# Rework of the gate preparation, the statistics and norm schedule, and the feed-forward weight load in the prologue

A Trainium2 kernel in raw Bass, reviewed for correctness before it was run.

## The reference

~~~python
import numpy as np
import jax
import jax.numpy as jnp
def _softmax(x, axis=-1):
    return jax.nn.softmax(x, axis=axis)
def _gelu(x):
    return jax.nn.gelu(x, approximate=True)
def _silu(x):
    return jax.nn.silu(x)
def _sigmoid(x):
    return jax.nn.sigmoid(x)
def _layernorm(x, axis=-1, eps=1e-05):
    m = jnp.mean(x, axis=axis, keepdims=True)
    v = jnp.var(x, axis=axis, keepdims=True)
    return (x - m) / jnp.sqrt(v + eps)
def _scatter_add(tgt, idx, src, axis=0):
    return tgt.at[idx].add(src)
def _segment_sum(src, seg, n):
    return jax.ops.segment_sum(src, seg, n)
kernel_name = 'mk_adaln_d1_jaxref_r8_b7d60c'
def setup_inputs(seed: int=0):
    np.random.seed(seed)
    _w = jnp.asarray
    def _L0_attn_setup():
        import jax, jax.numpy as jnp
        import numpy as np
        B, T, HID = (1, 256, 256)
        H = 16
        D = HID // H
        EPS = 1e-05
        def _layer_norm(x, eps=1e-05):
            mu = jnp.mean(x, axis=-1, keepdims=True)
            var = jnp.mean((x - mu) ** 2, axis=-1, keepdims=True)
            return (x - mu) * jax.lax.rsqrt(var + eps)
        def _feature_map(x, gamma, beta):
            return _layer_norm(x * gamma + beta)
        key = jax.random.key(seed)
        ks = jax.random.split(key, 8)
        s = HID ** (-0.5)
        return {'hidden_states': jax.random.normal(ks[0], (B, T, HID), jnp.float32), 'Wq': jax.random.normal(ks[1], (HID, HID), jnp.float32) * s, 'Wk': jax.random.normal(ks[2], (HID, HID), jnp.float32) * s, 'Wv': jax.random.normal(ks[3], (HID, HID), jnp.float32) * s, 'Wo': jax.random.normal(ks[4], (HID, HID), jnp.float32) * s, 'gamma': 1.0 + 0.1 * jax.random.normal(ks[5], (D,), jnp.float32), 'beta': 0.1 * jax.random.normal(ks[6], (D,), jnp.float32)}
    _L0_attn_in = _L0_attn_setup()
    def _L0_ffn_setup():
        import jax, jax.numpy as jnp
        import numpy as np
        DIM_IN = 256
        DIM_HIDDEN = 1024
        key = jax.random.key(seed)
        k_x, k_g, k_u, k_d = jax.random.split(key, 4)
        s_in = 1.0 / np.sqrt(DIM_IN)
        s_hid = 1.0 / np.sqrt(DIM_HIDDEN)
        x = jax.random.normal(k_x, (4, 256, DIM_IN), dtype=jnp.float32)
        w_gate = jax.random.uniform(k_g, (DIM_HIDDEN, DIM_IN), jnp.float32, -s_in, s_in)
        w_up = jax.random.uniform(k_u, (DIM_HIDDEN, DIM_IN), jnp.float32, -s_in, s_in)
        w_down = jax.random.uniform(k_d, (DIM_IN, DIM_HIDDEN), jnp.float32, -s_hid, s_hid)
        return {'x': x, 'w_gate': w_gate, 'w_up': w_up, 'w_down': w_down}
    _L0_ffn_in = _L0_ffn_setup()
    _L0_c = _w((lambda *s: np.random.randn(*s).astype(np.float32) * 0.05)(4, 256))
    _L0_wmod = _w((lambda *s: np.random.randn(*s).astype(np.float32) * 0.05)(256, 6 * 256) * 256 ** (-0.5))
    _d = {'L0_attn_hidden_states': _L0_attn_in['hidden_states'], 'L0_attn_Wq': _L0_attn_in['Wq'], 'L0_attn_Wk': _L0_attn_in['Wk'], 'L0_attn_Wv': _L0_attn_in['Wv'], 'L0_attn_Wo': _L0_attn_in['Wo'], 'L0_attn_gamma': _L0_attn_in['gamma'], 'L0_attn_beta': _L0_attn_in['beta'], 'L0_ffn_w_gate': _L0_ffn_in['w_gate'], 'L0_ffn_w_up': _L0_ffn_in['w_up'], 'L0_ffn_w_down': _L0_ffn_in['w_down'], 'L0_c': _L0_c, 'L0_wmod': _L0_wmod}
    _x0 = _d['L0_attn_hidden_states']
    _d['L0_attn_hidden_states'] = jax.random.normal(jax.random.fold_in(jax.random.key(seed), 1), (4, 1024, 256), dtype=_x0.dtype)
    del _x0
    return _d
def reference(L0_attn_hidden_states, L0_attn_Wq, L0_attn_Wk, L0_attn_Wv, L0_attn_Wo, L0_attn_gamma, L0_attn_beta, L0_ffn_w_gate, L0_ffn_w_up, L0_ffn_w_down, L0_c, L0_wmod):
    def _L0_attn_ref(hidden_states, Wq, Wk, Wv, Wo, gamma, beta):
        import jax, jax.numpy as jnp
        import numpy as np
        B, T, HID = (1, 256, 256)
        H = 16
        D = HID // H
        EPS = 1e-05
        def _layer_norm(x, eps=1e-05):
            mu = jnp.mean(x, axis=-1, keepdims=True)
            var = jnp.mean((x - mu) ** 2, axis=-1, keepdims=True)
            return (x - mu) * jax.lax.rsqrt(var + eps)
        def _feature_map(x, gamma, beta):
            return _layer_norm(x * gamma + beta)
        b, t, _ = hidden_states.shape
        q = (hidden_states @ Wq.T).reshape(b, t, H, D)
        k = (hidden_states @ Wk.T).reshape(b, t, H, D)
        v = (hidden_states @ Wv.T).reshape(b, t, H, D)
        q = _feature_map(q, gamma, beta)
        k = _feature_map(k, gamma, beta)
        q = q * D ** (-0.5)
        attn = jnp.einsum('bqhd,bkhd->bhqk', q, k) ** 2
        mask = jnp.tril(jnp.ones((t, t), dtype=bool))
        attn = jnp.where(mask, attn, 0.0)
        o = jnp.einsum('bhqk,bkhd->bqhd', attn, v)
        z = jnp.sum(attn, axis=-1)
        o = o / (jnp.swapaxes(z, 1, 2)[..., None] + EPS)
        o = o.reshape(b, t, H * D)
        return o @ Wo.T
    def _L0_ffn_ref(x, w_gate, w_up, w_down):
        import jax, jax.numpy as jnp
        import numpy as np
        DIM_IN = 256
        DIM_HIDDEN = 1024
        gate = jnp.einsum('bsd,hd->bsh', x, w_gate)
        up = jnp.einsum('bsd,hd->bsh', x, w_up)
        gated = jax.nn.silu(gate) * up
        return jnp.einsum('bsh,dh->bsd', gated, w_down)
    x = L0_attn_hidden_states
    mod = (_silu(L0_c) @ L0_wmod).reshape(L0_c.shape[0], 6, 1, -1)
    sa, ca, ga, sb, cb, gb = (mod[:, 0], mod[:, 1], mod[:, 2], mod[:, 3], mod[:, 4], mod[:, 5])
    ga = (2 * (ga >= 0) - 1) * jnp.maximum(jnp.abs(ga), 0.25)
    gb = (2 * (gb >= 0) - 1) * jnp.maximum(jnp.abs(gb), 0.25)
    h = _layernorm(x, axis=-1) * (1 + ca) + sa
    x = x + ga * _L0_attn_ref(h, L0_attn_Wq, L0_attn_Wk, L0_attn_Wv, L0_attn_Wo, L0_attn_gamma, L0_attn_beta)
    h = _layernorm(x, axis=-1) * (1 + cb) + sb
    x = x + gb * _L0_ffn_ref(h, L0_ffn_w_gate, L0_ffn_w_up, L0_ffn_w_down)
    return x
_drawn_inputs = setup_inputs
def setup_inputs(seed=0):
    import zlib
    import numpy as np
    out = dict(_drawn_inputs(seed))
    spreads = {}
    factors = {}
    for name, (base, spread) in spreads.items():
        noise = np.random.default_rng([zlib.crc32(name.encode()), seed]).standard_normal(out[name].shape)
        drawn = base * np.exp(spread * noise) if base else spread * noise
        out[name] = jnp.asarray(drawn.astype(out[name].dtype))
    for name, factor in factors.items():
        out[name] = (out[name] * factor).astype(out[name].dtype)
    return out
~~~

## The kernel before

This version passed the check below.

Parts that the change does not touch are left out, as marked.

~~~python
import numpy as np
import concourse.bass as bass
from concourse import mybir
from concourse.alu_op_type import AluOpType as ALU
P = 128
BATCH, SEQ, HID = 4, 1024, 256
HEADS, D = 16, 16
FFN = 1024
LN_EPS = 1e-5
ATT_EPS = 1e-5
KT = HID // P
TILES = BATCH * SEQ // P
TPB = SEQ // P
R = D - 1
NF = R * (R + 1) // 2
PARTS = 3
DV = D + 1
PAIRS = HEADS // 2
HALF = HEADS // 2
MT = FFN // P
ST = 4
SUPERS = TILES // ST
# ... lines 23 to 55 left out
def build(nc, x, w_q, w_k, w_v_t, w_o_t, gamma, beta, w_gate_t, w_up_t, w_down_t, c_t, w_mod, const32, const16, out):
# ... lines 57 to 59 left out
    ACT = mybir.ActivationFunctionType
    AX = mybir.AxisListType
    ctx = ExitStack()
    with ctx:
        def sb(name, shape, dt=F32):
            return ctx.enter_context(nc.sbuf_tensor(name, [P] + shape, dt))
        def ps(name, shape, dt=F32):
            return ctx.enter_context(nc.psum_tensor(name, [P] + shape, dt))
        def sem(name):
            return ctx.enter_context(nc.semaphore(name))
# ... lines 70 to 95 left out
        q16, k16 = sb("q16", [HEADS, 4, D], F16), sb("k16", [HEADS, 4, D], F16)
        vp = sb("vp", [2, HEADS, PARTS, DV], BF16)
        qT, kT = sb("qT", [PAIRS, P], F16), sb("kT", [PAIRS, P], F16)
        fk, fk_hi, fk_lo = sb("fk", [HEADS, P]), sb("fk_hi", [HEADS, P], F16), sb("fk_lo", [HEADS, P], F16)
        at, at_hi, at_lo = sb("at", [HEADS, P]), sb("at_hi", [HEADS, P], F16), sb("at_lo", [HEADS, P], F16)
        fq, fq_hi, fq_lo = sb("fq", [HEADS, P]), sb("fq_hi", [HEADS, P], F16), sb("fq_lo", [HEADS, P], F16)
        state = sb("state", [HEADS, DV])
        ms_r = sb("ms_r", [HEADS, DV])
        v_r1 = ms_r[:, :, 0:D]
        ms = sb("ms", [2, PARTS, HEADS, DV], BF16)
        den, rden, o_n = sb("den", [HEADS]), sb("rden", [HEADS]), sb("o_n", [HEADS, D])
        oT_hi, oT_lo = sb("oT_hi", [KT, P], F32R), sb("oT_lo", [KT, P], F32R)
        yg = sb("yg", [HID])
        h2_hi1, h2_lo1 = sb("h2_hi1", [KT, ST * P], F32R), sb("h2_lo1", [KT, ST * P], F32R)
        h2_hi = [wvo_hi[:, :, :, :].rearrange("p i k n -> p i (k n)"), h2_hi1[:, :, :]]
        h2_lo = [wvo_lo[:, :, :, :].rearrange("p i k n -> p i (k n)"), h2_lo1[:, :, :]]
        g_hi, g_lo = wqk_hi, wqk_lo
        w_in = fq[:, :, :].rearrange("p (i k a) n -> p i k (a n)", i=4, k=KT)
        gu, bet_bc = at[:, 0, :], at[:, 1, :]
        bias_r, bias_p = at[:, 2, :], at_hi[:, 0:3, :].bitcast(BF16)
        silu_cb = at[:, HALF:HEADS, :].rearrange("p (k b) n -> p k b n", k=KT)
        gtmp = [t[:, :, :].rearrange("p h n -> p (h n)") for t in (at, fq)]
        xn2 = raw[:, 0:ST * HID].rearrange("p (i n) -> p i n", i=ST)
        h2 = raw[:, ST * HID:2 * ST * HID].rearrange("p (k n) -> p k n", k=KT)
        sg = fq[:, 0:HALF, :].rearrange("p (k i) n -> p k (i n)", k=2)
        g = fq[:, HALF:HEADS, :].rearrange("p (k i) n -> p k (i n)", k=2)
        yb = fk[:, 0:HALF, :].rearrange("p (i k) n -> p i (k n)", i=ST)
        ob = fk[:, HALF:HEADS, :].rearrange("p (i k) n -> p i (k n)", i=ST)
        big = [ps("big0", [1024]), ps("big1", [1024])]
        acc = ps("acc", [2, 512])
        c0, c1 = ps("c0", [512]), ps("c1", [512])
        c2 = acc[:, 1, :]
        acc_h = acc[:, 0, 0:HEADS * DV].rearrange("p (h d) -> p h d", h=HEADS)
        c2_h = acc[:, 1, 0:HEADS * DV].rearrange("p (h d) -> p h d", h=HEADS)
        ld_small, ld_mod1, ld_mod2, ld_qk, ld_vo, ld_x0, ld_x, ld_ffn = (
            sem(n) for n in ("ld_small", "ld_mod1", "ld_mod2", "ld_qk", "ld_vo", "ld_x0", "ld_x", "ld_ffn"))
        pr = {n: sem("pr_" + n) for n in (
            "gu", "betbc", "siluc", "silucb", "mods", "gates", "wqk", "bias", "modt", "g1", "g2", "gfin", "wqkhi",
            "bp1", "br1", "bp2", "bp3", "rows0", "rows", "sel0", "sel", "vp0", "vp", "wvohi", "wvolo", "wqklo", "keep0", "keep",
            "fkpad", "gabs", "tick", "bn", "root")}
        nr = {n: sem("nr_" + n) for n in ("m", "mean", "d", "d2", "v", "a", "ae", "s", "y", "t", "u", "r")}
        names = ("xn", "xT", "hT", "h_hi", "h_split", "qk", "v", "sq",
                 "ss", "ra", "rs", "ry0", "rt0", "rt1", "ry", "qn", "q_hi", "k_hi", "q_lo", "k_lo", "v1", "vr1", "v2", "v3",
# ... lines 139 to 144 left out
        fb = {n: sem("f_" + n) for n in (
            "wfh", "wfl", "xn2", "hTp", "h2", "h2hi", "h2lo",
            "gate", "up", "sg", "g", "ghi", "glo", "down0", "down", "yb", "ob", "stored")}
        block = ctx.enter_context(nc.Block())
        @block.sync
        def _(sp):
            sp.dma_start(silu_c[:, :, :], c_t.rearrange("(k p) b -> p k b", p=P)).then_inc(ld_small, 16)
            sp.dma_start(c32[:, :], const32).then_inc(ld_small, 16)
            sp.dma_start(c16[:, :], const16).then_inc(ld_small, 16)
            sp.dma_start(gam[:, :], gamma).then_inc(ld_small, 16)
            sp.dma_start(bet[:, :], beta).then_inc(ld_small, 16)
            mod = w_mod.rearrange("(k p) n -> p k n", p=P)
            sp.dma_start(wmod[:, :, 0:2 * HID], mod[:, :, 0:2 * HID]).then_inc(ld_mod1, 16)
            for b in range(BATCH):
                sp.dma_start(xs[:, TPB * b:TPB * (b + 1), :],
                             x[SEQ * b:SEQ * (b + 1), :].rearrange("(t p) d -> p t d", p=P)).then_inc(ld_x if b else ld_x0, 16)
                if b == 0:
                    for i, w in enumerate((w_q, w_k, w_v_t, w_o_t)):
                        sp.dma_start(w_in[:, i, :, :], w.rearrange("(k p) n -> p k n", p=P)).then_inc(
                            ld_qk if i < 2 else ld_vo, 16)
                    sp.dma_start(wmod[:, :, 2 * HID:], mod[:, :, 2 * HID:]).then_inc(ld_mod2, 16)
            sp.wait_ge(pr["mods"], 2)
            sp.wait_ge(pr["gates"], 2)
            for i, (w, k) in enumerate(((w_gate_t, KT), (w_up_t, KT), (w_down_t, MT))):
                wait(sp, fb["wfl"], i)
                sp.dma_start(raw.rearrange("p (k n) -> p k n", k=k), w.rearrange("(k p) n -> p k n", p=P)).then_inc(ld_ffn, 16)
            with sp.Fori(0, SUPERS) as t:
                sp.wait_ge(fb["ob"], t + 1)
                sp.dma_start(out[bass.ds(t * ST * P, ST * P), :].rearrange("(t p) d -> p t d", p=P),
                             ob[:, :, :]).then_inc(fb["stored"], 16)
            sp.wait_ge(fb["stored"], 16 * SUPERS)
        def split_product(out_ap, a_hi, a_lo, b_hi, b_lo, ktiles, first=True, last=True):
            mm = None
            for k in range(ktiles):
                for i, (a, b) in enumerate(((a_hi, b_hi), (a_lo, b_hi), (a_hi, b_lo))):
                    mm = nc.tensor.matmul(out_ap, a(k), b(k), start=first and k == 0 and i == 0,
                                          stop=last and k == ktiles - 1 and i == 2, skip_group_check=True)
            return mm
        @block.tensor
        def _(pe):
            def modulations(params):
                for j, param in params:
                    for k in range(KT):
                        for i in range(KT):
                            o = (j * KT + k) * BATCH
                            mm = nc.tensor.matmul(big[0][:, o:o + BATCH],
                                                  wmod[:, i, param * HID + k * P:param * HID + (k + 1) * P],
                                                  silu_c[:, i, :], start=i == 0, stop=i == KT - 1)
                mm.then_inc(pr["mods"], 1)
            pe.wait_ge(pr["betbc"], 1)
            nc.tensor.matmul(acc[:, 0, 0:P], bet_bc, helmert, start=True, stop=True).then_inc(pr["bias"], 1)
# ... lines 196 to 206 left out
            def gate_rows():
# ... lines 208 to 210 left out
                for j, param in enumerate((2, 5)):
                    for b in range(BATCH):
                        dst = (big[1][:, b * HID:(b + 1) * HID] if j == 0 else
                               acc[:, b // 2, (b % 2) * HID:(b % 2 + 1) * HID])
                        for i in range(KT):
                            mm = nc.tensor.matmul(dst, silu_cb[:, i, b, :], wmod[:, i, param * HID:(param + 1) * HID],
                                                  start=i == 0, stop=i == KT - 1)
                    mm.then_inc(pr["gates"], 1)
            def x_transpose(n):
                pe.wait_ge(s["xn"], n + 1)
# ... lines 221 to 290 left out
            def query_features(n, i):
                pe.wait_ge(s[f"at{i}"], n + 1)
                for e in range(2):
                    mm = nc.tensor.matmul(big[i][:, e * 512:(e + 1) * 512], uq[64 * e:64 * e + 64, :],
                                          qT[64 * e:64 * e + 64, i * PAIRS // 2:(i + 1) * PAIRS // 2, :],
                                          start=True, stop=True)
                mm.then_inc(s[f"fq{i}p"], 1)
            def step(n, b, front, back, back2):
                wait(pe, s["yg"], n - 2)
# ... lines 300 to 311 left out
                if isinstance(n, int) and n == 0:
                    pe.wait_ge(pr["g1"], 1)
                    pe.wait_ge(pr["modt"], 4)
                pe.wait_ge(s["kT"], n + 1)
# ... lines 316 to 402 left out
            pe.wait_ge(pr["wvohi"], 1)
            pe.wait_ge(pr["wvolo"], 1)
            for n in range(4):
                step(n, n % 2, True, n > 0, n > 1)
# ... lines 407 to 410 left out
            step(TILES - 1, 1, False, True, True)
            pe.wait_ge(fb["wfh"], 3)
            pe.wait_ge(fb["wfl"], 3)
            pe.wait_ge(fb["h2hi"], 1)
# ... lines 415 to 443 left out
        def _(act):
            act.wait_ge(ld_small, 80)
            nc.scalar.activation(silu_c[:, :, :], silu_c[:, :, :], ACT.Silu).then_inc(pr["siluc"], 1)
            act.preload_act_table(ACT.Sqrt)
            def roots(time, first, last):
                act.wait_ge(nr["ae"], time)
                nc.scalar.activation(nb[:, first:last], na[:, first:last], ACT.Sqrt).then_inc(nr["s"], 1)
# ... lines 451 to 466 left out
            def o_hi(n):
                act.wait_ge(s["oTp"], n + 1)
                wait(act, s["y"], n)
                nc.scalar.activation(oT_hi[:, :, :].rearrange("p k n -> p (k n)"), c2[:, 0:HID],
                                     ACT.Copy).then_inc(s["oT_hi"], 1)
            def flat(t, i, w=P):
                return t[:, i * HALF:(i + 1) * HALF, 0:w]
            def key_features(n, i):
                src = big[i][:, :].rearrange("p (h n) -> p h n", h=HALF)[:, :, 0:NF]
                act.wait_ge(s[f"fk{i}p"], n + 1)
                wait(act, s[f"fkl{i}"], n)
                nc.scalar.activation(flat(fk, i, NF), src, ACT.Square).then_inc(s[f"fk{i}"], 1)
                wait(act, s[f"sdp{i}"], n)
                nc.scalar.activation(flat(fk_hi, i, NF), src, ACT.Square).then_inc(s[f"fkh{i}"], 1)
            def query_features(n, i):
                src = big[i][:, :].rearrange("p (h n) -> p h n", h=HALF)
                act.wait_ge(s[f"fq{i}p"], n + 1)
                wait(act, s[f"fql{i}"], n)
                nc.scalar.activation(flat(fq, i), src, ACT.Square).then_inc(s[f"fq{i}"], 1)
                wait(act, s[f"accp{i}"], n)
                nc.scalar.activation(flat(fq_hi, i), src, ACT.Square).then_inc(s[f"fqh{i}"], 1)
            def weights(n, i):
                act.wait_ge(s[f"sc{i}p"], n + 1)
                if isinstance(n, int) and n == 0:
                    act.wait_ge(pr["gfin"], 1)
                wait(act, s[f"atl{i}"], n)
                nc.scalar.activation(flat(at, i), big[i][:, :].rearrange("p (h n) -> p h n", h=HALF),
                                     ACT.Square).then_inc(s[f"at{i}"], 1)
            def weights_hi(n, i):
                act.wait_ge(s[f"am{i}"], n + 1)
                wait(act, s[f"intra{i}"], n)
                nc.scalar.activation(flat(at_hi, i), flat(at, i), ACT.Copy).then_inc(s[f"ath{i}"], 1)
            def modulate2(t):
                wait(act, fb["h2lo"], t)
                first = isinstance(t, int) and t == 0
                for k, c in enumerate((c0, c0 if first else c1)):
                    act.wait_ge(fb["hTp"], t * 2 + k + 1)
                    nc.scalar.activation(h2[:, k, :], c[:, :], ACT.Identity, scale=modt[:, 2, k, bass.ds(t * ST, 1)],
                                         bias=modt[:, 3, k, bass.ds(t * ST, 1)]).then_inc(fb["h2"], 1)
            def silu(t, m):
                act.wait_ge(fb["gate"], t * MT + m + 1)
                if isinstance(t, int) and t == 0:
                    wait(act, fb["g"], m - 1)
                else:
                    act.wait_ge(fb["g"], t * MT + m - 1)
                nc.scalar.activation(sg[:, m % 2, :], big[m % 2][:, 0:512], ACT.Silu).then_inc(fb["sg"], 1)
# ... lines 513 to 517 left out
            def step(n, b, front, back, back2):
                act.wait_ge(s["kTp"], n + 1)
                nc.scalar.activation(kT[:, :, :].rearrange("p j n -> p (j n)"), c1[:, :].bitcast(F16),
                                     ACT.Copy).then_inc(s["kT"], 1)
                if front:
                    modulate(n + 1)
# ... lines 524 to 532 left out
                nc.scalar.activation(vp[:, b, :, 0, 0:D], c2[:, 0:HID].rearrange("p (h d) -> p h d", d=D),
                                     ACT.Copy).then_inc(s["v1"], 1)
                weights(n, 0)
                weights(n, 1)
                if front:
                    head_roots(n + 1)
                query_features(n, 0)
                query_features(n, 1)
                if not front:
                    roots(3, 0, TILES - ST)
                    modulate2(0)
                if not front:
                    o_hi(n - 1)
                weights_hi(n, 0)
                weights_hi(n, 1)
            roots(1, 0, TPB)
            act.wait_ge(pr["wqk"], 1)
            nc.scalar.activation(wqk_hi[:, :, :].rearrange("p k n -> p (k n)"), big[1][:, :], ACT.Copy).then_inc(pr["wqkhi"], 1)
            act.wait_ge(ld_vo, 32)
            nc.scalar.activation(wvo_hi[:, :, :, :], w_in[:, 2:4, :, :], ACT.Copy).then_inc(pr["wvohi"], 1)
            act.wait_ge(pr["modt"], 2)
            modulate(0)
            head_squares(0)
            head_roots(0)
            act.wait_ge(pr["wvolo"], 1)
            for j in range(2):
                if j == 1:
                    roots(2, TPB, TILES)
                act.wait_ge(pr["gates"], j + 1)
                src = big[1][:, :] if j == 0 else acc[:, :, :].rearrange("p a n -> p (a n)")
                nc.scalar.activation(gtmp[1][:, j * BATCH * HID:(j + 1) * BATCH * HID], src, ACT.Abs).then_inc(pr["gabs"], 1)
            for n in range(4):
                step(n, n % 2, True, n > 0, n > 1)
                if n < 3:
                    act.wait_ge(ld_ffn, 16 * (n + 1))
                    nc.scalar.activation(wf_hi[:, n, :], raw, ACT.Copy).then_inc(fb["wfh"], 1)
            with act.Fori(2, TILES // 2 - 1) as u:
                step(u * 2, 0, True, True, True)
                step(u * 2 + 1, 1, True, True, True)
            step(TILES - 2, 0, True, True, True)
            step(TILES - 1, 1, False, True, True)
            act.preload_act_table(ACT.Silu)
            act.wait_ge(s["fql0"], TILES)
            silu(0, 0)
            silu(0, 1)
            o_hi(TILES - 1)
            silu(0, 2)
            silu(0, 3)
            modulate2(1)
            silu(0, 4)
            act.preload_act_table(ACT.Sqrt)
            roots(4, TILES - ST, TILES)
            act.preload_act_table(ACT.Silu)
            for m in range(5, MT):
                silu(0, m)
            with act.Fori(0, SUPERS // 2 - 1) as u:
                super_tile(u * 2 + 1, False)
# ... lines 590 to 592 left out
        def _(dve):
            tt, ts, cp = nc.vector.tensor_tensor, nc.vector.tensor_scalar, nc.vector.tensor_copy
            nc.vector.memset(vp[:, :, :, :, :], 0.0).then_inc(pr["vp0"], 1)
            nc.vector.memset(bias_rows[:, :], 0.0).then_inc(pr["rows0"], 1)
            nc.vector.memset(bias_sel[:, :], 0.0).then_inc(pr["sel0"], 1)
            nc.vector.memset(keep[:, :], 1.0).then_inc(pr["keep0"], 1)
            nc.vector.memset(state[:, :, :], 0.0).then_inc(s["state"], 1)
            dve.wait_ge(pr["keep0"], 1)
            nc.vector.memset(vp[:, :, :, 0, D:DV], 1.0).then_inc(pr["vp"], 1)
            for r in range(3):
                a = nc.vector.memset(bias_sel[32 * r:32 * r + 1, :], 1.0)
            a.then_inc(pr["sel"], 1)
            nc.vector.memset(keep[:, 0:TILES:TPB], 0.0).then_inc(pr["keep"], 1)
            nc.vector.memset(fk_hi[:, :, NF:P], 0.0)
            nc.vector.memset(fk_lo[:, :, NF:P], 0.0).then_inc(pr["fkpad"], 1)
            dve.wait_ge(ld_small, 80)
            ts(gu, helmert, gam[:, 0:1], None, ALU.mult).then_inc(pr["gu"], 1)
            ts(bet_bc, ident, 0.0, bet[:, 0:1], ALU.mult, ALU.add).then_inc(pr["betbc"], 1)
            dve.wait_ge(pr["bias"], 1)
            b_full = acc[:, 0, 0:P]
# ... lines 613 to 623 left out
            dve.wait_ge(pr["siluc"], 1)
            cp(silu_cb[:, :, :, :], silu_c[:, :, :].unsqueeze(3).broadcast_to([P, KT, BATCH, P])).then_inc(pr["silucb"], 1)
            def stats(first, last):
                for t in range(first, last):
                    nc.vector.bn_stats(bn[:, t, :], xs[:, t, :]).then_inc(pr["bn"], 1)
            def modulation_rows(first, last):
                dve.wait_ge(pr["mods"], last // 2)
                for j in range(first, last):
                    src = big[0][:, j * KT * BATCH:(j + 1) * KT * BATCH].rearrange("p (k b) -> p k b", k=KT)
# ... lines 633 to 636 left out
                    a.then_inc(pr["modt"], 1)
            def norms(time, first, last):
                m_e, v_e, m_o, v_o = (bn[:, first:last, i] for i in (1, 2, 4, 5))
                a, b, d, mu, r = (x[:, first:last] for x in (na, nb, nd, mean, rstd))
                tt(d, m_e, m_o, ALU.add).then_inc(nr["m"], 1)
                dve.wait_ge(nr["m"], time)
                ts(mu, d, 0.5, None, ALU.mult).then_inc(nr["mean"], 1)
                tt(a, v_e, v_o, ALU.add).then_inc(nr["v"], 1)
                dve.wait_ge(nr["mean"], time)
                tt(d, m_e, m_o, ALU.subtract).then_inc(nr["d"], 1)
                dve.wait_ge(nr["d"], time)
                nc.vector.scalar_tensor_tensor(r, d, 0.25, d, ALU.mult, ALU.mult).then_inc(nr["d2"], 1)
                dve.wait_ge(nr["v"], time)
                dve.wait_ge(nr["d2"], time)
                nc.vector.scalar_tensor_tensor(d, a, 1.0 / HID, r, ALU.mult, ALU.add).then_inc(nr["a"], 1)
                dve.wait_ge(nr["a"], time)
                ts(a, d, LN_EPS, None, ALU.add).then_inc(nr["ae"], 1)
                dve.wait_ge(nr["s"], time)
                nc.vector.reciprocal(d, b).then_inc(nr["y"], 1)
                dve.wait_ge(nr["y"], time)
                nc.vector.scalar_tensor_tensor(b, d, -0.5, d, ALU.mult, ALU.mult).then_inc(nr["t"], 1)
                dve.wait_ge(nr["t"], time)
                tt(r, b, a, ALU.mult).then_inc(nr["u"], 1)
                dve.wait_ge(nr["u"], time)
                nc.vector.scalar_tensor_tensor(r, r, 1.5, d, ALU.add, ALU.mult).then_inc(nr["r"], 1)
                dve.wait_ge(nr["r"], time)
            def row(n):
                return xs[:, bass.ds(n, 1), :].rearrange("p a d -> p (a d)")
            def layer_norm(n):
                wait(dve, s["xT"], n)
                ts(xn[:, :], row(n), mean[:, bass.ds(n, 1)], rstd[:, bass.ds(n, 1)],
                   ALU.subtract, ALU.mult).then_inc(s["xn"], 1)
            def split_h(n, b):
                dve.wait_ge(s["hT"], n + 1)
# ... lines 671 to 674 left out
            def head_sums(n):
                dve.wait_ge(s["sq"], n + 1)
                nc.vector.tensor_reduce(rt[:, :], sq[:, :, :], axis=AX.X, op=ALU.add).then_inc(s["ss"], 1)
                dve.wait_ge(s["ss"], n + 1)
                ts(ra[:, :], rt[:, :], 1.0 / D, LN_EPS, ALU.mult, ALU.add).then_inc(s["ra"], 1)
            def head_norms(n, ms_of=None, b=0):
                part = [ms[:, b, i, :, :].rearrange("p h d -> p (h d)") for i in range(PARTS)]
                rest = ms_r[:, :, :].rearrange("p h d -> p (h d)")
                m = ms_of
                if n is not None:
                    dve.wait_ge(s["rs"], n + 1)
                    nc.vector.reciprocal(ry[:, :], rs[:, :]).then_inc(s["ry0"], 1)
                if m is not None:
                    dve.wait_ge(s["msp"], m + 1)
                    wait(dve, s["accp1"], m - 1)
                    ts(part[0], c2[:, 0:HEADS * DV], keep[:, bass.ds(m, 1)], None, ALU.mult).then_inc(s["ms1"], 1)
                if n is not None:
                    dve.wait_ge(s["ry0"], n + 1)
                    nc.vector.scalar_tensor_tensor(rt[:, :], ry[:, :], -0.5, ry[:, :], ALU.mult,
                                                   ALU.mult).then_inc(s["rt0"], 1)
                if m is not None:
                    dve.wait_ge(s["ms1"], m + 1)
                    dve.wait_ge(s["v3"], m + 1)
                    nc.vector.scalar_tensor_tensor(rest, c2[:, 0:HEADS * DV], keep[:, bass.ds(m, 1)], part[0],
                                                   ALU.mult, ALU.subtract).then_inc(s["msr"], 1)
                if n is not None:
                    dve.wait_ge(s["rt0"], n + 1)
                    tt(rt[:, :], rt[:, :], ra[:, :], ALU.mult).then_inc(s["rt1"], 1)
                if m is not None:
                    dve.wait_ge(s["msr"], m + 1)
                    cp(part[1], rest).then_inc(s["ms2"], 1)
                if n is not None:
                    dve.wait_ge(s["rt1"], n + 1)
                    nc.vector.scalar_tensor_tensor(rt[:, :], rt[:, :], 1.5, ry[:, :], ALU.add, ALU.mult).then_inc(s["ry"], 1)
                if m is not None:
                    dve.wait_ge(s["ms2"], m + 1)
                    tt(part[2], rest, part[1], ALU.subtract).then_inc(s["ms3"], 1)
                if n is not None:
                    dve.wait_ge(s["ry"], n + 1)
                    tt(qn[:, :, :], c0[:, :].rearrange("p (h d) -> p h d", d=D),
                       rt[:, :].unsqueeze(2).broadcast_to([P, 2 * HEADS, D]), ALU.mult).then_inc(s["qn"], 1)
                    dve.wait_ge(s["qn"], n + 1)
                    wait(dve, s["qTp"], n)
# ... lines 718 to 730 left out
            def update_state(n):
                dve.wait_ge(s["sdp1"], n + 1)
                nc.vector.scalar_tensor_tensor(state[:, :, :].rearrange("p h d -> p (h d)"),
                                               state[:, :, :].rearrange("p h d -> p (h d)"), keep[:, bass.ds(n, 1)],
                                               c2[:, 0:HEADS * DV], ALU.mult, ALU.add).then_inc(s["state"], 1)
            def normalize(n):
                dve.wait_ge(s["intra1"], n + 1)
                ts(den[:, :], acc_h[:, :, D], D * ATT_EPS, None, ALU.add).then_inc(s["den"], 1)
                dve.wait_ge(s["den"], n + 1)
                nc.vector.reciprocal(rden[:, :], den[:, :]).then_inc(s["rden"], 1)
                dve.wait_ge(s["rden"], n + 1)
                tt(o_n[:, :, :], acc_h[:, :, 0:D], rden[:, :].unsqueeze(2).broadcast_to([P, HEADS, D]),
                   ALU.mult).then_inc(s["o_n"], 1)
            def o_lo(n):
                dve.wait_ge(s["oT_hi"], n + 1)
                tt(oT_lo[:, :, :].rearrange("p k n -> p (k n)"), c2[:, 0:HID],
                   oT_hi[:, :, :].rearrange("p k n -> p (k n)").bitcast(F32), ALU.subtract).then_inc(s["oT_lo"], 1)
            def gate_y(n):
                dve.wait_ge(s["y"], n + 1)
                wait(dve, s["x1"], n)
                tt(yg[:, :], c1[:, 0:HID], gates[:, 0, bass.ds(n // TPB, 1), :].rearrange("p a d -> p (a d)"),
                   ALU.mult).then_inc(s["yg"], 1)
            def stats2(n):
                dve.wait_ge(s["x1"], n + 1)
                nc.vector.bn_stats(bn[:, bass.ds(n, 1), :].rearrange("p a d -> p (a d)"), row(n)).then_inc(s["bn2"], 1)
            def low(name, n, i, w=P):
                full, hi, lo = {"fk": (fk, fk_hi, fk_lo), "at": (at, at_hi, at_lo), "fq": (fq, fq_hi, fq_lo)}[name]
# ... lines 758 to 778 left out
            def gated(t, m):
                i = m % 2
                dve.wait_ge(fb["sg"], t * MT + m + 1)
                dve.wait_ge(fb["up"], t * MT + m + 1)
                tt(g[:, i, :], big[i][:, 512:1024], sg[:, i, :], ALU.mult).then_inc(fb["g"], 1)
                dve.wait_ge(fb["g"], t * MT + m + 1)
                cp(g_hi[:, i, :], g[:, i, :]).then_inc(fb["ghi"], 1)
# ... lines 786 to 796 left out
            def step(n, b, front, back, back2):
# ... lines 798 to 818 left out
                if not front:
                    norms(3, 0, TILES - ST)
                    layer_norm2(0)
                    split_h2(0, 1)
                if front and not (isinstance(n, int) and n == TILES - 2):
                    layer_norm(n + 2)
                if back:
                    normalize(n - 1)
                if not front:
                    o_lo(n - 1)
            dve.wait_ge(pr["vp"], 1)
            dve.wait_ge(pr["fkpad"], 1)
            dve.wait_ge(pr["keep"], 1)
            dve.wait_ge(ld_x0, 16)
            stats(0, TPB)
            modulation_rows(0, 2)
            dve.wait_ge(pr["bn"], TPB)
            norms(1, 0, TPB)
            layer_norm(0)
            dve.wait_ge(pr["wqkhi"], 1)
            tt(wqk_lo[:, :, :].rearrange("p k n -> p (k n)"), big[1][:, :],
               wqk_hi[:, :, :].rearrange("p k n -> p (k n)").bitcast(F32), ALU.subtract).then_inc(pr["wqklo"], 1)
            split_h(0, 0)
            dve.wait_ge(pr["wvohi"], 1)
            tt(wvo_lo[:, :, :, :], w_in[:, 2:4, :, :], wvo_hi[:, :, :, :].bitcast(F32), ALU.subtract).then_inc(pr["wvolo"], 1)
            head_sums(0)
            head_norms(0)
            layer_norm(1)
            dve.wait_ge(ld_x, 16 * (BATCH - 1))
            stats(TPB, TILES)
            dve.wait_ge(pr["bn"], TILES)
            norms(2, TPB, TILES)
            modulation_rows(2, 4)
            for j in range(2):
                dve.wait_ge(pr["gabs"], j + 1)
                src = big[1][:, :] if j == 0 else acc[:, :, :].rearrange("p a n -> p (a n)")
                cols = slice(j * BATCH * HID, (j + 1) * BATCH * HID)
                a = ts(gtmp[0][:, cols], src, 0.0, 2.0, ALU.is_ge, ALU.mult)
            a.then_inc(pr["g1"], 1)
            b = ts(gtmp[1], gtmp[1], 0.25, None, ALU.max)
            b.then_inc(pr["g2"], 1)
            dve.wait_ge(pr["g1"], 1)
            dve.wait_ge(pr["g2"], 1)
            nc.vector.scalar_tensor_tensor(gates[:, :, :, :].rearrange("p j b n -> p (j b n)"), gtmp[0], -1.0,
                                           gtmp[1], ALU.add, ALU.mult).then_inc(pr["gfin"], 1)
            dve.wait_ge(pr["gfin"], 1)
            for n in range(4):
                step(n, n % 2, True, n > 0, n > 1)
            with dve.Fori(2, TILES // 2 - 1) as u:
                step(u * 2, 0, True, True, True)
                step(u * 2 + 1, 1, True, True, True)
            step(TILES - 2, 0, True, True, True)
            step(TILES - 1, 1, False, True, True)
            low("at", TILES - 1, 0)
            low("at", TILES - 1, 1)
            dve.wait_ge(s["fql1"], TILES)
            gate_y(TILES - 2)
            stats2(TILES - 3)
            gated(0, 0)
            stats2(TILES - 2)
            gated(0, 1)
            normalize(TILES - 1)
            o_lo(TILES - 1)
            layer_norm2(1)
            gate_y(TILES - 1)
            dve.wait_ge(fb["down0"], 1)
            gated(0, 2)
            stats2(TILES - 1)
            gated(0, 3)
            gated(0, 4)
            split_h2(1, 0)
            norms(4, TILES - ST, TILES)
            for m in range(5, MT):
                gated(0, m)
# ... lines 893 to 898 left out
        def _(pool):
            nc.gpsimd.memset(tick[:, :], 0.0).then_inc(pr["tick"], 1)
            pool.wait_ge(pr["tick"], 1)
            def low_parts(n):
                pool.wait_ge(s["k_hi"], n + 1)
                nc.gpsimd.tensor_tensor(k16[:, :, 1:4:2, :], qn[:, HEADS:, :].unsqueeze(2).broadcast_to([P, HEADS, 2, D]),
                                        k16[:, :, 0:4:2, :], ALU.subtract).then_inc(s["k_lo"], 1)
            def mask(n):
                for i in range(2):
                    a = at[:, i * HALF:(i + 1) * HALF, :]
                    pool.wait_ge(s[f"at{i}"], n + 1)
                    nc.gpsimd.tensor_tensor(tick[:, 2 + i:3 + i], tick[:, 0:1], tick[:, 1:2], ALU.add).then_inc(pr["tick"], 1)
                    nc.gpsimd.affine_select(out=a, in_=a, pattern=[[0, HALF], [1, P]], compare_op=ALU.is_ge, fill=0.0,
                                            base=0, channel_multiplier=-1).then_inc(s[f"am{i}"], 1)
            def residual(n):
                pool.wait_ge(s["yg"], n + 1)
                x1 = xs[:, bass.ds(n, 1), :].rearrange("p a d -> p (a d)")
                nc.gpsimd.tensor_tensor(x1, x1, yg[:, :], ALU.add).then_inc(s["x1"], 1)
            def third_v(n, b):
                pool.wait_ge(s["v2"], n + 1)
                nc.gpsimd.tensor_tensor(vp[:, b, :, 2, 0:D], v_r1, vp[:, b, :, 1, 0:D], ALU.subtract).then_inc(s["v3"], 1)
            def low_fq(n, i):
                pool.wait_ge(s[f"fqh{i}"], n + 1)
                hs = slice(i * HALF, (i + 1) * HALF)
                nc.gpsimd.tensor_tensor(fq_lo[:, hs, :], fq[:, hs, :], fq_hi[:, hs, :], ALU.subtract).then_inc(s[f"fql{i}"], 1)
            def step(n, b, front, back, back2):
                third_v(n, b)
                mask(n)
                if front:
                    low_parts(n + 1)
                if back2:
                    residual(n - 2)
                low_fq(n, 0)
                low_fq(n, 1)
            low_parts(0)
            for n in range(4):
                step(n, n % 2, True, n > 0, n > 1)
                if n < 3:
                    pool.wait_ge(fb["wfh"], n + 1)
                    nc.gpsimd.tensor_tensor(wf_lo[:, n, :], raw, wf_hi[:, n, :].bitcast(F32),
                                            ALU.subtract).then_inc(fb["wfl"], 1)
            with pool.Fori(2, TILES // 2 - 1) as u:
                step(u * 2, 0, True, True, True)
                step(u * 2 + 1, 1, True, True, True)
            step(TILES - 2, 0, True, True, True)
            step(TILES - 1, 1, False, True, True)
            residual(TILES - 2)
            residual(TILES - 1)
            def finish(t):
                pool.wait_ge(fb["yb"], t + 1)
                wait(pool, fb["stored"], t * 16)
                nc.gpsimd.tensor_tensor(ob[:, :, :], xs[:, bass.ds(t * ST, ST), :], yb[:, :, :], ALU.add).then_inc(fb["ob"], 1)
            finish(0)
            with pool.Fori(1, SUPERS) as t:
                finish(t)
def kernel(L0_attn_hidden_states, L0_attn_Wq, L0_attn_Wk, L0_attn_Wv, L0_attn_Wo, L0_attn_gamma, L0_attn_beta,
           L0_ffn_w_gate, L0_ffn_w_up, L0_ffn_w_down, L0_c, L0_wmod):
    import numpy as _np
    import concourse.bacc as _bacc
    from concourse.bass_utils import run_bass_kernel_spmd as _run
    const32, const16 = shape_constants()
    arrays = {
        "in_x": _np.asarray(L0_attn_hidden_states).reshape(BATCH * SEQ, HID),
        "in_wq": _np.asarray(L0_attn_Wq),
        "in_wk": _np.asarray(L0_attn_Wk),
        "in_wv_t": _np.asarray(L0_attn_Wv).T,
        "in_wo_t": _np.asarray(L0_attn_Wo).T,
        "in_gamma": _np.tile(_np.asarray(L0_attn_gamma), P // D).reshape(P, 1),
        "in_beta": _np.tile(_np.asarray(L0_attn_beta), P // D).reshape(P, 1),
# ... lines 968 to 977 left out
    args = [nc.dram_tensor(k, a.shape, mybir.dt.from_np(a.dtype), kind="ExternalInput").ap() for k, a in arrays.items()]
    out = nc.dram_tensor("out", (BATCH * SEQ, HID), mybir.dt.float32, kind="ExternalOutput").ap()
# ... lines 980 to 983 left out
~~~

## The change

The change shortens the prologue. Gate magnitudes go straight into `gates` and gate signs into `raw`, so `at` and `fq` are no longer scratch for the gates and the first attention step need not wait for them. The final gate arithmetic moves behind step 0, and the norms of batches 1 to 3 move behind step 1. Statistics of batch 1 start as soon as its rows arrive, and the feed-forward weight loading and splitting shift one step later.

~~~diff
--- before.py
+++ after.py
@@ -113,9 +113,9 @@
         w_in = fq[:, :, :].rearrange("p (i k a) n -> p i k (a n)", i=4, k=KT)
         gu, bet_bc = at[:, 0, :], at[:, 1, :]
         bias_r, bias_p = at[:, 2, :], at_hi[:, 0:3, :].bitcast(BF16)
         silu_cb = at[:, HALF:HEADS, :].rearrange("p (k b) n -> p k b n", k=KT)
-        gtmp = [t[:, :, :].rearrange("p h n -> p (h n)") for t in (at, fq)]
+        sign = raw
         xn2 = raw[:, 0:ST * HID].rearrange("p (i n) -> p i n", i=ST)
         h2 = raw[:, ST * HID:2 * ST * HID].rearrange("p (k n) -> p k n", k=KT)
         sg = fq[:, 0:HALF, :].rearrange("p (k i) n -> p k (i n)", k=2)
         g = fq[:, HALF:HEADS, :].rearrange("p (k i) n -> p k (i n)", k=2)
@@ -162,10 +162,9 @@
                     for i, w in enumerate((w_q, w_k, w_v_t, w_o_t)):
                         sp.dma_start(w_in[:, i, :, :], w.rearrange("(k p) n -> p k n", p=P)).then_inc(
                             ld_qk if i < 2 else ld_vo, 16)
                     sp.dma_start(wmod[:, :, 2 * HID:], mod[:, :, 2 * HID:]).then_inc(ld_mod2, 16)
-            sp.wait_ge(pr["mods"], 2)
-            sp.wait_ge(pr["gates"], 2)
+            sp.wait_ge(pr["gfin"], 1)
             for i, (w, k) in enumerate(((w_gate_t, KT), (w_up_t, KT), (w_down_t, MT))):
                 wait(sp, fb["wfl"], i)
                 sp.dma_start(raw.rearrange("p (k n) -> p k n", k=k), w.rearrange("(k p) n -> p k n", p=P)).then_inc(ld_ffn, 16)
             with sp.Fori(0, SUPERS) as t:
@@ -486,10 +485,8 @@
                 wait(act, s[f"accp{i}"], n)
                 nc.scalar.activation(flat(fq_hi, i), src, ACT.Square).then_inc(s[f"fqh{i}"], 1)
             def weights(n, i):
                 act.wait_ge(s[f"sc{i}p"], n + 1)
-                if isinstance(n, int) and n == 0:
-                    act.wait_ge(pr["gfin"], 1)
                 wait(act, s[f"atl{i}"], n)
                 nc.scalar.activation(flat(at, i), big[i][:, :].rearrange("p (h n) -> p h n", h=HALF),
                                      ACT.Square).then_inc(s[f"at{i}"], 1)
             def weights_hi(n, i):
@@ -553,20 +550,19 @@
             act.wait_ge(pr["modt"], 2)
             modulate(0)
             head_squares(0)
             head_roots(0)
-            act.wait_ge(pr["wvolo"], 1)
             for j in range(2):
-                if j == 1:
-                    roots(2, TPB, TILES)
                 act.wait_ge(pr["gates"], j + 1)
                 src = big[1][:, :] if j == 0 else acc[:, :, :].rearrange("p a n -> p (a n)")
-                nc.scalar.activation(gtmp[1][:, j * BATCH * HID:(j + 1) * BATCH * HID], src, ACT.Abs).then_inc(pr["gabs"], 1)
+                nc.scalar.activation(gates[:, j, :, :].rearrange("p b n -> p (b n)"), src, ACT.Abs).then_inc(pr["gabs"], 1)
             for n in range(4):
                 step(n, n % 2, True, n > 0, n > 1)
-                if n < 3:
-                    act.wait_ge(ld_ffn, 16 * (n + 1))
-                    nc.scalar.activation(wf_hi[:, n, :], raw, ACT.Copy).then_inc(fb["wfh"], 1)
+                if n == 1:
+                    roots(2, TPB, TILES)
+                if n > 0:
+                    act.wait_ge(ld_ffn, 16 * n)
+                    nc.scalar.activation(wf_hi[:, n - 1, :], raw, ACT.Copy).then_inc(fb["wfh"], 1)
             with act.Fori(2, TILES // 2 - 1) as u:
                 step(u * 2, 0, True, True, True)
                 step(u * 2 + 1, 1, True, True, True)
             step(TILES - 2, 0, True, True, True)
@@ -840,31 +836,35 @@
                wqk_hi[:, :, :].rearrange("p k n -> p (k n)").bitcast(F32), ALU.subtract).then_inc(pr["wqklo"], 1)
             split_h(0, 0)
             dve.wait_ge(pr["wvohi"], 1)
             tt(wvo_lo[:, :, :, :], w_in[:, 2:4, :, :], wvo_hi[:, :, :, :].bitcast(F32), ALU.subtract).then_inc(pr["wvolo"], 1)
+            dve.wait_ge(ld_x, 16)
+            stats(TPB, 2 * TPB)
             head_sums(0)
             head_norms(0)
             layer_norm(1)
             dve.wait_ge(ld_x, 16 * (BATCH - 1))
-            stats(TPB, TILES)
-            dve.wait_ge(pr["bn"], TILES)
-            norms(2, TPB, TILES)
+            stats(2 * TPB, TILES)
             modulation_rows(2, 4)
             for j in range(2):
                 dve.wait_ge(pr["gabs"], j + 1)
                 src = big[1][:, :] if j == 0 else acc[:, :, :].rearrange("p a n -> p (a n)")
-                cols = slice(j * BATCH * HID, (j + 1) * BATCH * HID)
-                a = ts(gtmp[0][:, cols], src, 0.0, 2.0, ALU.is_ge, ALU.mult)
+                a = ts(sign[:, j * BATCH * HID:(j + 1) * BATCH * HID], src, 0.0, 2.0, ALU.is_ge, ALU.mult)
             a.then_inc(pr["g1"], 1)
-            b = ts(gtmp[1], gtmp[1], 0.25, None, ALU.max)
-            b.then_inc(pr["g2"], 1)
-            dve.wait_ge(pr["g1"], 1)
-            dve.wait_ge(pr["g2"], 1)
-            nc.vector.scalar_tensor_tensor(gates[:, :, :, :].rearrange("p j b n -> p (j b n)"), gtmp[0], -1.0,
-                                           gtmp[1], ALU.add, ALU.mult).then_inc(pr["gfin"], 1)
-            dve.wait_ge(pr["gfin"], 1)
+            def gate_values():
+                flat_gates = gates[:, :, :, :].rearrange("p j b n -> p (j b n)")
+                ts(flat_gates, flat_gates, 0.25, None, ALU.max).then_inc(pr["g2"], 1)
+                dve.wait_ge(pr["g1"], 1)
+                dve.wait_ge(pr["g2"], 1)
+                nc.vector.scalar_tensor_tensor(flat_gates, sign, -1.0, flat_gates, ALU.add, ALU.mult).then_inc(pr["gfin"], 1)
+                dve.wait_ge(pr["gfin"], 1)
             for n in range(4):
                 step(n, n % 2, True, n > 0, n > 1)
+                if n == 0:
+                    gate_values()
+                if n == 1:
+                    dve.wait_ge(pr["bn"], TILES)
+                    norms(2, TPB, TILES)
             with dve.Fori(2, TILES // 2 - 1) as u:
                 step(u * 2, 0, True, True, True)
                 step(u * 2 + 1, 1, True, True, True)
             step(TILES - 2, 0, True, True, True)
@@ -932,11 +932,11 @@
                 low_fq(n, 1)
             low_parts(0)
             for n in range(4):
                 step(n, n % 2, True, n > 0, n > 1)
-                if n < 3:
-                    pool.wait_ge(fb["wfh"], n + 1)
-                    nc.gpsimd.tensor_tensor(wf_lo[:, n, :], raw, wf_hi[:, n, :].bitcast(F32),
+                if n > 0:
+                    pool.wait_ge(fb["wfh"], n)
+                    nc.gpsimd.tensor_tensor(wf_lo[:, n - 1, :], raw, wf_hi[:, n - 1, :].bitcast(F32),
                                             ALU.subtract).then_inc(fb["wfl"], 1)
             with pool.Fori(2, TILES // 2 - 1) as u:
                 step(u * 2, 0, True, True, True)
                 step(u * 2 + 1, 1, True, True, True)
~~~

## The check

The check is the build for the chip, then a run in the instruction-level simulator with its race detector on. The run must end, and the outputs must be finite and agree with the reference within bounds. The ways it can end:

A. it passes
B. a data race: two accesses to the same memory (SBUF, PSUM or DRAM) that nothing orders, a PSUM bank conflict among them
C. a semaphore race: a wait that different increments can meet, or an increment or clear that is not ordered with a wait and can change what the wait sees
D. deadlock or hang: instructions wait on each other for ever, whether the build finds the cycle, the simulator stops, or the run times out
E. NaN or inf turns up in an output or on the way
F. wrong values: finite, but they differ from the reference by more than the check allows
G. a read of memory that was never written or still holds another tile's data, or an access out of bounds
H. the build refuses the kernel: no space, an operand or instruction that the hardware rules do not allow, or a check of the builder such as low-precision accumulation
I. the chip stops the program with an error

## The review, before the run

**Input loads and `ld_x` (least trusted).** SP issues the rows of batches 1, 2 and 3 back to back with `.then_inc(ld_x if b else ld_x0, 16)`. No wait stands between them, so three DMAs can be in flight on one semaphore whose final value is 48.

The old code waited only for `16 * (BATCH - 1)`, the full 48, which is unambiguous. The new code adds `dve.wait_ge(ld_x, 16)` and then reads `xs[:, 8:16, :]` in `stats(TPB, 2 * TPB)`.

Sixteen is not a property of the batch 1 DMA. The Trainium skill's DMA page says a DMA's increments come from up to 16 engines that finish independently. It adds that two DMAs in flight on one semaphore can satisfy a threshold before the first has landed. Ten increments from batch 1, four from batch 2 and two from batch 3 make 16. Sharing the SP queue does not order completions.

The rest of the file avoids this shape:
- `ld_x0` is separate from `ld_x`, `ld_mod1` from `ld_mod2`, and `ld_qk` from `ld_vo`.
- `ld_small` is waited at its full 80.
- `ld_ffn` and `stored` use partial thresholds, but the next DMA is issued only after a consumer of the previous one (`wait(sp, fb["wfl"], i)`, and `ob` behind `stored`).

Nothing similar separates the `ld_x` DMAs. A detector that asks which increments can meet the wait should object here. If it models one queue as FIFO, the wait passes.

**`sign = raw`.** `raw` needs 2048 columns and `sign` uses 2·4·256 = 2048. The old SP waits on `mods` and `gates` suggest that `raw` overlays `wmod`; its definition is not shown.
- If it starts at column 0 of the flattened `wmod`, sign j=0 covers columns 0 to 1023, parameters 0 to 3 of k=0. Their last reads are covered by `mods` 2 (waited in `modulation_rows(2, 4)`) and `gates` 1 (through `gabs`).
- Parameter 5, still being read for j=1, lies at 1280–1535 and 2816–3071. The j=1 sign write waits for `gabs` 2.
- A different offset could collide, which leaves a small residual risk.

**`raw` reload.** SP now waits for `gfin`. It follows the last read of `sign` and transitively follows `gates` 2 and `mods` 2. Safe.

**`gates`.** ACT writes both halves. DVE has waited for `gabs` 2 before `gate_values`. The in-place max and the final product are separated by a wait on `g2`. `gate_y` runs on DVE after `gfin`. Safe.

**`at` and `fq` without the old waits.** ACT waits for `gates` 2 before step 0, so PE has finished with `silu_cb`. PE waits for `wvolo` before its steps, so `fq0p` orders ACT's write to `fq` after the last read of `w_in`. Safe.

**PSUM.** `big[1]` and `acc` are read by ACT, then by DVE behind `gabs`. PE's step 0 still waits for `g1`, which the j=1 sign instruction increments. Safe.

**Deferred norms.** DVE runs `norms(2, ...)` after step 1 and ACT runs `roots(2, ...)` after step 1, so `ae` 2 and `s` 2 meet. Through step 1, `layer_norm(n + 2)` reaches only tile 3, which `norms(1, 0, 8)` covers. The `bn` counts are 8, 16 and 32, and the wait for `TILES` comes after all of them. No cycle found.

**Feed-forward weights.** ACT waits for `ld_ffn` 16, 32, 48 after steps 1, 2, 3. Pool waits for `wfh` 1, 2, 3, and SP waits for `wfl` 1, 2. Counts match. `gfin` comes after step 0, so the first load does not depend on its consumers.

**Numerics.** (2·(g≥0) − 1)·max(|g|, 0.25) is unchanged. Abs was already used on this path.

Chances: A 19%, B 11%, C 63%, D 3%, E 0.5%, F 1.5%, G 1%, H 0.5%, I 0.5%.

Forecast: C

## The result

The version failed with a semaphore race.

~~~text
SemaphoreRace: DVE (I-4662) waits for semaphore $106 ld_x >= 16, which can be met by SP (I-64) (incremented it to 16) and also by SP (I-66) (incremented it to 48): on hardware the wait may pass after either.
~~~

## The repair

A later version passed the same check. Against the failing version:

~~~diff
--- before.py
+++ after.py
@@ -121,20 +121,21 @@
         g = fq[:, HALF:HEADS, :].rearrange("p (k i) n -> p k (i n)", k=2)
         yb = fk[:, 0:HALF, :].rearrange("p (i k) n -> p i (k n)", i=ST)
         ob = fk[:, HALF:HEADS, :].rearrange("p (i k) n -> p i (k n)", i=ST)
         big = [ps("big0", [1024]), ps("big1", [1024])]
         acc = ps("acc", [2, 512])
         c0, c1 = ps("c0", [512]), ps("c1", [512])
         c2 = acc[:, 1, :]
         acc_h = acc[:, 0, 0:HEADS * DV].rearrange("p (h d) -> p h d", h=HEADS)
         c2_h = acc[:, 1, 0:HEADS * DV].rearrange("p (h d) -> p h d", h=HEADS)
-        ld_small, ld_mod1, ld_mod2, ld_qk, ld_vo, ld_x0, ld_x, ld_ffn = (
-            sem(n) for n in ("ld_small", "ld_mod1", "ld_mod2", "ld_qk", "ld_vo", "ld_x0", "ld_x", "ld_ffn"))
+        ld_small, ld_mod1, ld_mod2, ld_qk, ld_vo, ld_ffn = (
+            sem(n) for n in ("ld_small", "ld_mod1", "ld_mod2", "ld_qk", "ld_vo", "ld_ffn"))
+        ld_x = [sem(f"ld_x{b}") for b in range(BATCH)]
         pr = {n: sem("pr_" + n) for n in (
             "gu", "betbc", "siluc", "silucb", "mods", "gates", "wqk", "bias", "modt", "g1", "g2", "gfin", "wqkhi",
             "bp1", "br1", "bp2", "bp3", "rows0", "rows", "sel0", "sel", "vp0", "vp", "wvohi", "wvolo", "wqklo", "keep0", "keep",
             "fkpad", "gabs", "tick", "bn", "root")}
         nr = {n: sem("nr_" + n) for n in ("m", "mean", "d", "d2", "v", "a", "ae", "s", "y", "t", "u", "r")}
         names = ("xn", "xT", "hT", "h_hi", "h_split", "qk", "v", "sq",
                  "ss", "ra", "rs", "ry0", "rt0", "rt1", "ry", "qn", "q_hi", "k_hi", "q_lo", "k_lo", "v1", "vr1", "v2", "v3",
                  "qTp", "kTp", "qT", "kT", "fk0p", "fk1p", "fk0", "fk1", "fkh0", "fkh1", "fkl0", "fkl1",
                  "sc0p", "sc1p", "at0", "at1", "am0", "am1", "ath0", "ath1", "atl0", "atl1",
@@ -151,19 +152,19 @@
             sp.dma_start(silu_c[:, :, :], c_t.rearrange("(k p) b -> p k b", p=P)).then_inc(ld_small, 16)
             sp.dma_start(c32[:, :], const32).then_inc(ld_small, 16)
             sp.dma_start(c16[:, :], const16).then_inc(ld_small, 16)
             sp.dma_start(gam[:, :], gamma).then_inc(ld_small, 16)
             sp.dma_start(bet[:, :], beta).then_inc(ld_small, 16)
             mod = w_mod.rearrange("(k p) n -> p k n", p=P)
             sp.dma_start(wmod[:, :, 0:2 * HID], mod[:, :, 0:2 * HID]).then_inc(ld_mod1, 16)
             for b in range(BATCH):
                 sp.dma_start(xs[:, TPB * b:TPB * (b + 1), :],
-                             x[SEQ * b:SEQ * (b + 1), :].rearrange("(t p) d -> p t d", p=P)).then_inc(ld_x if b else ld_x0, 16)
+                             x[SEQ * b:SEQ * (b + 1), :].rearrange("(t p) d -> p t d", p=P)).then_inc(ld_x[b], 16)
                 if b == 0:
                     for i, w in enumerate((w_q, w_k, w_v_t, w_o_t)):
                         sp.dma_start(w_in[:, i, :, :], w.rearrange("(k p) n -> p k n", p=P)).then_inc(
                             ld_qk if i < 2 else ld_vo, 16)
                     sp.dma_start(wmod[:, :, 2 * HID:], mod[:, :, 2 * HID:]).then_inc(ld_mod2, 16)
             sp.wait_ge(pr["gfin"], 1)
             for i, (w, k) in enumerate(((w_gate_t, KT), (w_up_t, KT), (w_down_t, MT))):
                 wait(sp, fb["wfl"], i)
                 sp.dma_start(raw.rearrange("p (k n) -> p k n", k=k), w.rearrange("(k p) n -> p k n", p=P)).then_inc(ld_ffn, 16)
@@ -819,37 +820,38 @@
                 if front and not (isinstance(n, int) and n == TILES - 2):
                     layer_norm(n + 2)
                 if back:
                     normalize(n - 1)
                 if not front:
                     o_lo(n - 1)
             dve.wait_ge(pr["vp"], 1)
             dve.wait_ge(pr["fkpad"], 1)
             dve.wait_ge(pr["keep"], 1)
-            dve.wait_ge(ld_x0, 16)
+            dve.wait_ge(ld_x[0], 16)
             stats(0, TPB)
             modulation_rows(0, 2)
             dve.wait_ge(pr["bn"], TPB)
             norms(1, 0, TPB)
             layer_norm(0)
             dve.wait_ge(pr["wqkhi"], 1)
             tt(wqk_lo[:, :, :].rearrange("p k n -> p (k n)"), big[1][:, :],
                wqk_hi[:, :, :].rearrange("p k n -> p (k n)").bitcast(F32), ALU.subtract).then_inc(pr["wqklo"], 1)
             split_h(0, 0)
             dve.wait_ge(pr["wvohi"], 1)
             tt(wvo_lo[:, :, :, :], w_in[:, 2:4, :, :], wvo_hi[:, :, :, :].bitcast(F32), ALU.subtract).then_inc(pr["wvolo"], 1)
-            dve.wait_ge(ld_x, 16)
+            dve.wait_ge(ld_x[1], 16)
             stats(TPB, 2 * TPB)
             head_sums(0)
             head_norms(0)
             layer_norm(1)
-            dve.wait_ge(ld_x, 16 * (BATCH - 1))
-            stats(2 * TPB, TILES)
+            for b in (2, 3):
+                dve.wait_ge(ld_x[b], 16)
+                stats(b * TPB, (b + 1) * TPB)
             modulation_rows(2, 4)
             for j in range(2):
                 dve.wait_ge(pr["gabs"], j + 1)
                 src = big[1][:, :] if j == 0 else acc[:, :, :].rearrange("p a n -> p (a n)")
                 a = ts(sign[:, j * BATCH * HID:(j + 1) * BATCH * HID], src, 0.0, 2.0, ALU.is_ge, ALU.mult)
             a.then_inc(pr["g1"], 1)
             def gate_values():
                 flat_gates = gates[:, :, :, :].rearrange("p j b n -> p (j b n)")
                 ts(flat_gates, flat_gates, 0.25, None, ALU.max).then_inc(pr["g2"], 1)
~~~

## Why

**The fault.** On the SP queue the loop `for b in range(BATCH):` loads the rows of `xs` and ends each DMA with `.then_inc(ld_x if b else ld_x0, 16)`. Batch 0 has its own semaphore. Batches 1, 2 and 3 all add 16 to `ld_x`, which ends at 48. No wait stands between these three DMAs: the weight loads and the second `wmod` load belong to `b == 0`, and the next SP wait, `sp.wait_ge(pr["gfin"], 1)`, comes after the loop.

Before the change, the only wait on `ld_x` was `dve.wait_ge(ld_x, 16 * (BATCH - 1))`, that is 48. It needs every increment of all three DMAs, so their order does not matter.

The change adds a second, lower wait:

`dve.wait_ge(ld_x, 16)`
`stats(TPB, 2 * TPB)`

The code means "batch 1 has landed". The wait only says that 16 increments have arrived on a semaphore that three unordered DMAs feed. Batch 2 or batch 3 alone could supply them, or a mixture of all three.

**The message.** The tool names the DVE wait `ld_x >= 16` and two SP increments that can meet it. I-64 took the value to 16 and I-66 took it to 48. Counting by 16 in issue order, those are the loads for b = 1 and b = 3. Since nothing orders one before the other, the wait has no unique producer. The increment to 32, by b = 2, is not named.

**The repair.** Two parts cure the fault:
- `ld_x = [sem(f"ld_x{b}") for b in range(BATCH)]` with `.then_inc(ld_x[b], 16)` gives each batch its own semaphore, which one DMA takes from 0 to 16.
- `dve.wait_ge(ld_x[1], 16)` before `stats(TPB, 2 * TPB)` can then be met only by the batch 1 load, and only once all of it has landed.

This is a cure, not a silenced check: the wait now implies the fact that `stats` relies on.

The old wait for 48 cannot survive the split, so waits on `ld_x[2]` and `ld_x[3]` replace it. Placing each one directly before its own batch's `stats` is a matter of schedule. Both waits followed by `stats(2 * TPB, TILES)` should serve as well (not run). The `bn` total stays at 32.

Turning `ld_x0` into `ld_x[0]` has nothing to do with the fault, because batch 0 already had a semaphore to itself.

Dropping the early wait and running `stats(TPB, 2 * TPB)` after the wait for 48 would also remove the ambiguity, at the cost of the early start (not run).

**The rest of the change.** The repair keeps `sign = raw`, the gate values written in place, the norms after step 1 and the later feed-forward loads. The repaired version passed, so none of these fails the check there.

**Not settled.** The message does not show whether the tool models single engine increments or only whole DMAs. It also does not show whether `stats` would have read wrong data in the failing run, or whether a data race on `xs` would have been reported next.

## On a chip

Yes, it could do harm: the Trainium skill's page "DMA: Bandwidth & Descriptors" says that a DMA's increments come from engines that finish independently, and reports stale partitions read on trn2 when two DMAs in flight shared one semaphore. Here `bn_stats` could read rows of batch 1 that have not landed, and the mean and variance of those rows would be wrong without any error. This rests on the skill page and the code; no chip run of this kernel is shown.

## The review in hindsight

The forecast was right, in letter and in place. The deciding step was to ask which increments can reach 16, not which one was meant to: "Sixteen is not a property of the batch 1 DMA." The review had first noted that the three loads are issued "back to back" with no wait between them. It then compared other DMA semaphores in the file and found that for the partial thresholds it named, on `ld_ffn` and `stored`, a consumer holds back the next DMA.

One doubt was left open by the sentence "If it models one queue as FIFO, the wait passes." The review had already stated that "Sharing the SP queue does not order completions", so this alternative was about the checker only, and the run shows that the checker does not assume it.

The doubt left over `sign = raw` ("A different offset could collide") could not be closed from the lines shown, since the definition of `raw` is left out. The repaired version keeps that line and passed.

## What to carry to other kernels

When a change adds an earlier, lower wait on a semaphore that several DMAs increment, list every increment that can be in flight at that moment and ask whether each mixture reaching the threshold means the same thing. A wait for the full total of all DMAs that increment the semaphore cannot be met before their last increment; for a lower threshold, look for what holds the later DMAs back until the wait has passed. Issue order on one queue does not do that, so where nothing else holds the later DMAs back, give each separately awaited transfer its own semaphore.
